# A change to a kernel

A Trainium2 kernel in Tile for eight cores. Each change is traced through the code before it is run; then its result is given, and at the end why.

## The inputs

From the reference program:

~~~python
kernel_name = 'mk_conv_seq_d1_conv_nchw256_8f67ee'
_drawn_inputs = setup_float32
def setup_float32(seed: int = 0):
    np.random.seed(seed)
    _w = jnp.asarray
    def _rec_inputs():
        import jax
        import jax.numpy as jnp
        _gk = jax.random.key(0)
        x = 7.22e-05 + 1 * jax.random.normal(jax.random.fold_in(_gk, 1), (32, 256, 32, 32), jnp.float32)
        return x
    x = _rec_inputs()
    def _L0_conv_setup():
        import jax, jax.numpy as jnp
        import numpy as np
        GROUPS = 8
        EPS = 1e-05
        def _group_norm(x, w, b):
            B, C, H, W = x.shape
            xr = x.reshape(B, GROUPS, C // GROUPS, H, W)
            mean = xr.mean(axis=(2, 3, 4), keepdims=True)
            var = xr.var(axis=(2, 3, 4), keepdims=True)
            h = (xr - mean) * jax.lax.rsqrt(var + EPS)
            h = h.reshape(B, C, H, W)
            return h * w[None, :, None, None] + b[None, :, None, None]
        key = jax.random.key(0)
        ks = jax.random.split(key, 4)
        B, C, H, W = (32, 256, 32, 32)
        x = jax.random.normal(ks[0], (B, C, H, W), dtype=jnp.float32)
        norm_w = jnp.ones((C,), dtype=jnp.float32)
        norm_b = jnp.zeros((C,), dtype=jnp.float32)
        qkv_w = jax.random.normal(ks[1], (3 * C, C), dtype=jnp.float32) * (1.0 / np.sqrt(C))
        qkv_b = jnp.zeros((3 * C,), dtype=jnp.float32)
        proj_w = jax.random.normal(ks[2], (C, C), dtype=jnp.float32) * (1.0 / np.sqrt(C))
        proj_b = jnp.zeros((C,), dtype=jnp.float32)
        return {'x': x, 'norm_w': norm_w, 'norm_b': norm_b, 'qkv_w': qkv_w, 'qkv_b': qkv_b, 'proj_w': proj_w, 'proj_b': proj_b}
    _L0_conv_all = _L0_conv_setup()
    _L0_conv_in = {k: v for k, v in _L0_conv_all.items() if k in ('norm_w', 'norm_b', 'qkv_w', 'qkv_b', 'proj_w', 'proj_b', )}
    del _L0_conv_all
    return {
        "x": x,
        "L0_conv_norm_w": _L0_conv_in["norm_w"],
        "L0_conv_norm_b": _L0_conv_in["norm_b"],
        "L0_conv_qkv_w": _L0_conv_in["qkv_w"],
        "L0_conv_qkv_b": _L0_conv_in["qkv_b"],
        "L0_conv_proj_w": _L0_conv_in["proj_w"],
        "L0_conv_proj_b": _L0_conv_in["proj_b"],
    }
def setup_float32(seed=0):
    import zlib
    import numpy as np
    out = dict(_drawn_inputs(seed))
    spreads = {'L0_conv_norm_w': (1.0, 0.2),
     'L0_conv_norm_b': (0.0, 0.1),
     'L0_conv_qkv_b': (0.0, 0.1),
     'L0_conv_proj_b': (0.0, 0.1)}
    factors = {}
    for name, (base, spread) in spreads.items():
        noise = np.random.default_rng([zlib.crc32(name.encode()), seed]).standard_normal(out[name].shape)
        drawn = base * np.exp(spread * noise) if base else spread * noise
        out[name] = jnp.asarray(drawn.astype(out[name].dtype))
    for name, factor in factors.items():
        out[name] = (out[name] * factor).astype(out[name].dtype)
    return out
def setup_inputs():
    return {k: jnp.asarray(v).astype(jnp.bfloat16) for k, v in setup_float32(0).items()}
~~~

## The kernel

This version passes the check below.

~~~python
import itertools
from concourse import mybir
from concourse import bass
from concourse.libnrt import PhysicalAddress, get_dma_mask_from_physical, logical_to_physical_core_id
from concourse.masks import make_identity
BF = mybir.dt.bfloat16
F32 = mybir.dt.float32
ALU = mybir.AluOpType
ACTF = mybir.ActivationFunctionType
ENG = mybir.EngineType
NB = 4
BLOCKS = [(b, q, 512) for b in range(NB - 1) for q in (0, 512)]
BLOCKS += [(NB - 1, q, 256) for q in range(0, 1024, 256)]
NCH = len(BLOCKS)
LN_SAFE = 40.0
def input_shard_spec():
    return {}
def target_of(arm):
    rank = arm.logical % 8
    pa = PhysicalAddress.from_phys(
        logical_to_physical_core_id(arm.logical - rank, arm.node_id_4), node_id=arm.node_id_4
    )
    return rank, pa
def kernel(tc, ins, outs):
    nc = tc.nc
    x = ins["x"].rearrange("b c h w -> b c (h w)")
    out = outs[0].rearrange("b c h w -> b c (h w)")
    with (
        tc.sbuf_pool(name="big", bufs=1) as big,
        tc.sbuf_pool(name="work", bufs=2) as work,
        tc.psum_pool(name="ps", bufs=2) as ps,
        tc.manual_schedule(engines={ENG.PE, ENG.Activation, ENG.DVE, ENG.Pool, ENG.SP}),
    ):
        land = [big.tile([128, 2, 7, nq], BF, name=f"land{n}") for n, (_, _, nq) in enumerate(BLOCKS)]
        xt = [big.tile([128, 2, 1024], BF, name=f"xt{b}") for b in range(NB)]
        wqkv = big.tile([128, 6, 256], BF, name="wqkv")
        wp = big.tile([128, 2, 256], BF, name="wp")
        vrow = big.tile([14, 128], BF, name="vrow")
        nc.scalar.preload_act_table_set("natural_log_exp_and_others")
        for arm in tc.SwitchCoreId([ENG.SP, ENG.Activation], n=128):
            src = x[arm.logical % 8 * NB].rearrange("(h p) n -> p h n", p=128)
            nc.sync.dma_start(out=xt[0][:, 0:1], in_=src[:, 0:1])
            nc.scalar.dma_start(out=xt[0][:, 1:2], in_=src[:, 1:2])
        nc.scalar.dma_start(out=wqkv[:], in_=ins["L0_conv_qkv_w"].rearrange("(t p) c -> p t c", p=128))
        nc.scalar.dma_start(out=wp[:], in_=ins["L0_conv_proj_w"].rearrange("(t p) c -> p t c", p=128))
        r0 = 0
        for nm, n in (("L0_conv_norm_w", 2), ("L0_conv_norm_b", 2), ("L0_conv_qkv_b", 6), ("L0_conv_proj_b", 2)):
            nc.sync.dma_start(out=vrow[r0:r0 + n, :], in_=ins[nm].rearrange("(t p) -> t p", p=128))
            r0 += n
        warm = big.tile([128, 512], BF, name="warm")
        nc.vector.memset(warm[:], 0.0)
        ident = big.tile([128, 128], BF, name="ident")
        make_identity(nc, ident[:])
        G = big.tile([128, 128], F32, name="G")
        nc.vector.memset(G[:], 0.0)
        for g in range(4):
            nc.vector.memset(G[32 * g:32 * g + 32, 32 * g:32 * g + 32], 1.0 / 32)
        ones = big.tile([128, 128], BF, name="ones")
        nc.gpsimd.memset(ones[:], 1.0)
        spare = work.tile([128, 8, 512], BF, name="P", tag="P")
        junk = spare[:, 0:2, :].rearrange("p a n -> p (a n)")
        mine = big.tile([128, NCH], F32, name="mine")
        flags = big.tile([128, 7, NCH], F32, name="flags")
        nc.gpsimd.memset(flags[:], 0.0)
        def mm_tile(dt=F32, n=512):
            return ps.tile([128, n], dt, name="mm", tag="mm", bufs=4)
        def sp_tile(dt=F32, n=2 * 512):
            return ps.tile([128, n], dt, name="sp", tag="sp", bufs=2)
        wps = sp_tile(F32, 512)
        def warm_up(k):
            for _ in range(k):
                nc.tensor.matmul(wps[:], lhsT=warm[:, 0:128], rhs=warm[:], start=True, stop=True)
        warm_up(9)
        M32 = big.tile([128, 2, 256], F32, name="M32")
        Mbf = big.tile([128, 2, 256], BF, name="Mbf")
        W32 = big.tile([128, 2, 256], F32, name="W32")
        Wbf = big.tile([128, 2, 256], BF, name="Wbf")
        wpT = big.tile([128, 2, 256], BF, name="wpT")
        vec = big.tile([128, 12], F32, name="vec")
        vecb = big.tile([128, 12], BF, name="vecb")
        cst = big.tile([128, 4], F32, name="cst")
        vt = [big.tile([128, 8, 256], BF, name=f"vt{i}") for i in range(2)]
        state = [dict() for _ in range(NB)]
        late = []
        def flush():
            todo = sorted(late, key=lambda t: t[0])
            late.clear()
            for _, f in todo:
                f()
        def stats_dve(b, h):
            s = state[b]
            if "mv" not in s:
                s["mv"] = work.tile([128, 2, 2], F32, name="mv", tag="mv")
            st = work.tile([128, 2, 6], F32, name="st", tag="st")
            ag = work.tile([128, 2], F32, name="ag", tag="ag")
            for i in range(2):
                nc.vector.bn_stats(st[:, i, :], xt[b][:, h, i * 512:(i + 1) * 512])
            nc.vector.bn_aggr(ag[:], st[:].rearrange("p a s -> p (a s)"))
            nc.vector.tensor_copy(s["mv"][:, 0, h:h + 1], ag[:, 0:1])
            nc.vector.scalar_tensor_tensor(s["mv"][:, 1, h:h + 1], ag[:, 0:1], ag[:, 0:1], ag[:, 1:2],
                                           op0=ALU.mult, op1=ALU.add)
        def stats_act(b, h):
            s = state[b]
            if "mv" not in s:
                s["mv"] = work.tile([128, 2, 2], F32, name="mv", tag="mv")
            nc.scalar.activation(junk, xt[b][:, h, :], ACTF.Identity, scale=1.0 / 1024,
                                 accum_out=s["mv"][:, 0, h:h + 1])
            nc.scalar.activation(junk, xt[b][:, h, :], ACTF.Square, scale=1.0 / 32,
                                 accum_out=s["mv"][:, 1, h:h + 1])
        def group(b):
            s = state[b]
            gps = mm_tile(F32, 4)
            nc.tensor.matmul(gps[:], lhsT=G[:], rhs=s["mv"][:].rearrange("p s h -> p (s h)"), start=True, stop=True)
            v2 = work.tile([128, 2], F32, name="v2", tag="v2")
            r = work.tile([128, 2], F32, name="r", tag="r")
            a = work.tile([128, 2], F32, name="a", tag="a")
            gm = work.tile([128, 2], F32, name="gm", tag="gm")
            mb = work.tile([128, 2], BF, name="mb", tag="mb")
            nc.vector.tensor_copy(gm[:], gps[:, 0:2])
            nc.vector.tensor_mul(v2[:], gm[:], gm[:])
            nc.vector.scalar_tensor_tensor(v2[:], gps[:, 2:4], 1e-5, v2[:], op0=ALU.add, op1=ALU.subtract)
            nc.scalar.activation(v2[:], v2[:], ACTF.Ln)
            nc.scalar.activation(r[:], v2[:], ACTF.Exp, scale=-0.5)
            nc.gpsimd.tensor_copy(mb[:], gm[:])
            nc.gpsimd.tensor_tensor(a[:], r[:], vec[:, 0:2], op=ALU.mult)
            s.update(r=r, a=a, mb=mb)
        def scale_one(b, key, src):
            s = state[b]
            s[key] = dst = work.tile([128, 2, 256], BF, name=key, tag=key)
            if key == "Mb" or b == 0:
                nc.vector.tensor_scalar_mul(dst[:, 0, :], src[:, 0, :], s["r"][:, 0:1])
                if b or key == "Wb":
                    nc.vector.tensor_scalar_mul(dst[:, 1, :], src[:, 1, :], s["r"][:, 1:2])
                else:
                    nc.scalar.activation(dst[:, 1, :], src[:, 1, :], ACTF.Identity, scale=s["r"][:, 1:2])
            else:
                for h in range(2):
                    nc.gpsimd.tensor_scalar_mul(dst[:, h, :], src[:, h, :], s["r"][:, h:h + 1])
        def offset(b, key, w, k):
            s = state[b]
            ups = mm_tile(F32, 2)
            for h in range(2):
                for c in range(2):
                    nc.tensor.matmul(ups[:, h:h + 1], lhsT=s[w][:, c, h * 128:(h + 1) * 128],
                                     rhs=s["mb"][:, c:c + 1], start=(c == 0), stop=(c == 1))
            s[key] = u = work.tile([128, 2], F32, name=key, tag=key, bufs=3)
            nc.vector.tensor_sub(u[:], cst[:, 2 * k:2 * k + 2], ups[:])
            if k == 0:
                nc.vector.tensor_mul(u[:], u[:], s["a"][:])
        def proj_t(b, q, h):
            s = state[b]
            if "t" not in s:
                s["t"] = work.tile([128, 2, 1024], BF, name="t", tag="t")
            p = mm_tile()
            for c in range(2):
                nc.tensor.matmul(p[:], lhsT=s["Mb"][:, c, h * 128:(h + 1) * 128],
                                 rhs=xt[b][:, c, q * 512:(q + 1) * 512], start=(c == 0), stop=(c == 1))
            return p
        def evac_t(b, q, h, p):
            s = state[b]
            dst = s["t"][:, h, q * 512:(q + 1) * 512]
            if h:
                nc.vector.tensor_scalar(dst, p[:], s["a"][:, h:h + 1], s["ut"][:, h:h + 1],
                                        op0=ALU.mult, op1=ALU.add)
            else:
                nc.scalar.activation(dst, p[:], ACTF.Identity, scale=s["a"][:, h:h + 1], bias=s["ut"][:, h:h + 1])
        def proj_v(b, j):
            s = state[b]
            p = mm_tile()
            for jj in range(2):
                for c in range(2):
                    nc.tensor.matmul(p[:, jj * 256:(jj + 1) * 256],
                                     lhsT=xt[b][:, c, (2 * j + jj) * 128:(2 * j + jj + 1) * 128],
                                     rhs=s["Wb"][:, c, :], start=(c == 0), stop=(c == 1))
            dst = vt[b % 2][:, 2 * j:2 * j + 2, :]
            copy = nc.vector.tensor_copy if j % 2 else nc.scalar.copy
            late.append((0, lambda: copy(dst, p[:].rearrange("p (j n) -> p j n", j=2))))
        blk = [dict() for _ in range(NCH)]
        def scores(n):
            b, q0, nq = BLOCKS[n]
            s = state[b]
            P = work.tile([128, 8, nq], BF, name="P", tag="P")
            A = work.tile([128, 2, nq], BF, name="A", tag="A")
            D = work.tile([128, nq], BF, name="D", tag="D")
            blk[n].update(P=P, D=D)
            def add(k):
                if k == 1:
                    nc.vector.tensor_add(A[:], P[:, 0:2, :], P[:, 2:4, :])
                else:
                    nc.vector.tensor_add(A[:], A[:], P[:, 2 * k:2 * k + 2, :])
                if k == 3:
                    nc.vector.tensor_add(D[:], A[:, 0, :], A[:, 1, :])
            g = 1024 // nq
            for k in range(8 // g):
                sp = sp_tile()
                for jj in range(g):
                    j = g * k + jj
                    for c in range(2):
                        nc.tensor.matmul(sp[:, jj * nq:(jj + 1) * nq], lhsT=xt[b][:, c, j * 128:(j + 1) * 128],
                                         rhs=s["t"][:, c, q0:q0 + nq], start=(c == 0), stop=(c == 1))
                flush()
                nc.scalar.activation(P[:, g * k:g * k + g, :], sp[:].rearrange("p (j n) -> p j n", j=g),
                                     ACTF.Exp, scale=1.0 / 16)
                for m in range(g * k // 2, g * (k + 1) // 2):
                    if m:
                        late.append((1, lambda m=m: add(m)))
                yield
        def attend(n, cc):
            b, q0, nq = BLOCKS[n]
            P, D = blk[n]["P"], blk[n]["D"]
            og = work.tile([128, 2, nq], BF, name="og", tag="og", bufs=3)
            rz = work.tile([128, 512], F32, name="rz", tag="rz")
            blk[n]["og"] = og
            def invert(zb):
                ln = work.tile([128, 512], F32, name="ln", tag="ln")
                nc.scalar.activation(ln[:, 0:nq], zb[:, 0:nq], ACTF.Ln)
                nc.scalar.activation(rz[:, 0:nq], ln[:, 0:nq], ACTF.Exp, scale=-1.0)
                late.append((3, lambda: nc.vector.tensor_reduce(
                    mine[:, n:n + 1], ln[:, 0:nq], axis=mybir.AxisListType.X, op=ALU.max, apply_absolute_value=True)))
            def finish(h, p):
                o = work.tile([128, 512], F32, name="o", tag="o")
                nc.vector.tensor_mul(o[:, 0:nq], p[:, 0:nq], rz[:, 0:nq])
                nc.vector.scalar_tensor_tensor(og[:, h, :], o[:, 0:nq], state[b]["uo"][:, h:h + 1],
                                               xt[b][:, h, q0:q0 + nq], op0=ALU.add, op1=ALU.add)
                ship(n, h, cc)
            for h in range(2):
                p = mm_tile()
                for jq in range(2):
                    for j in range(4 * jq, 4 * jq + 4):
                        nc.tensor.matmul(p[:, 0:nq], lhsT=vt[b % 2][:, j, h * 128:(h + 1) * 128], rhs=P[:, j, :],
                                         start=(j == 0), stop=(j == 7))
                    if h == 0 and jq == 1:
                        zb = mm_tile()
                        nc.tensor.matmul(zb[:, 0:nq], lhsT=ones[:], rhs=D[:], start=True, stop=True)
                        late.append((0, lambda zb=zb: invert(zb)))
                    if jq == 1:
                        late.append((2, lambda h=h, p=p: finish(h, p)))
                    yield
        def ship(n, h, cc):
            b, q0, nq = BLOCKS[n]
            og, sem = blk[n]["og"], cc.sems[2 * n + h]
            nc.sync.dma_start(out=out[b, h * 128:(h + 1) * 128, q0:q0 + nq], in_=og[:, h, :])
            for arm in tc.SwitchCoreId([ENG.Pool, ENG.SP], n=128):
                rank, pa = target_of(arm)
                if rank:
                    cc.remote_dma(
                        land[n][:, h, rank - 1], og[:, h, :], remote_sem=sem, pid=pa.pnc, routing_id=pa.rid,
                        dma_engine_mask=get_dma_mask_from_physical(arm.pa.phys, pa.phys),
                    )
                else:
                    if n + h == 0:
                        cc.wait_entry_barrier(synchronizes=[*(t[:] for t in land), flags[:]])
                    tot = 0
                    for r in range(1, 8):
                        src = logical_to_physical_core_id(arm.logical + r, arm.node_id_4)
                        tot += get_dma_mask_from_physical(src, arm.pa.phys).bit_count()
                    cc.wait_inc(sem, tot, acquire=[land[n][:, h]])
                    dst = out.rearrange("(r b) (h p) n -> b h p r n", b=NB, p=128)
                    nc.sync.dma_start(out=dst[b, h, :, 1:8, q0:q0 + nq], in_=land[n][:, h])
        def ship_flags(cc):
            for arm in tc.SwitchCoreId([ENG.Pool], n=128):
                rank, pa = target_of(arm)
                if rank:
                    cc.remote_dma(
                        flags[:, rank - 1], mine[:], remote_sem=cc.sems[2 * NCH], pid=pa.pnc, routing_id=pa.rid,
                        dma_engine_mask=get_dma_mask_from_physical(arm.pa.phys, pa.phys),
                    )
                else:
                    tot = 0
                    for r in range(1, 8):
                        src = logical_to_physical_core_id(arm.logical + r, arm.node_id_4)
                        tot += get_dma_mask_from_physical(src, arm.pa.phys).bit_count()
                    cc.wait_inc(cc.sems[2 * NCH], tot, acquire=[flags[:]])
        def run(*streams):
            todo = [[0, k, g] for k, g in streams]
            while todo:
                st = min(todo, key=lambda t: (t[0] + 0.5) / t[1])
                st[0] += 1
                if next(st[2], "end") == "end" or st[0] == st[1]:
                    for _ in st[2]:
                        pass
                    todo.remove(st)
        with tc.collective(replica_groups=[list(range(8))], shared_outs=[*(t[:] for t in land), flags[:]], sems=2 * NCH + 1) as cc:
            stats_act(0, 0)
            stats_dve(0, 1)
            for b in range(1, NB):
                nc.vector.memset(xt[b][:, 0:2, 0:1], 0.0)
            for arm in tc.SwitchCoreId([ENG.SP], n=128):
                for b in range(1, NB):
                    nc.sync.dma_start(out=xt[b][:], in_=x[arm.logical % 8 * NB + b].rearrange("(h p) n -> p h n", p=128))
            mps = sp_tile(F32, 512)
            for h in range(2):
                for o in range(2):
                    nc.tensor.matmul(mps[:, h * 256:(h + 1) * 256], lhsT=wqkv[:, o, h * 128:(h + 1) * 128],
                                     rhs=wqkv[:, 2 + o, :], start=(o == 0), stop=(o == 1))
            vps = mm_tile(BF, 16)
            nc.tensor.transpose(vps[:, 0:12], vrow[0:12, :], ident[0:12, 0:12])
            nc.vector.tensor_copy(vec[:], vps[:, 0:12])
            nc.gpsimd.tensor_copy(vecb[:], vec[:])
            for h in range(2):
                nc.scalar.activation(M32[:, h, :], mps[:, h * 256:(h + 1) * 256], ACTF.Identity, scale=vec[:, h:h + 1])
            group(0)
            tps = mm_tile(BF)
            for o in range(2):
                for t in range(2):
                    nc.tensor.transpose(tps[:, o * 256 + t * 128:o * 256 + (t + 1) * 128],
                                        wp[:, t, o * 128:(o + 1) * 128], ident[:])
            warm_up(3)
            nc.vector.tensor_copy(Mbf[:], mps[:, 0:512].rearrange("p (h n) -> p h n", h=2))
            scale_one(0, "Mb", M32)
            p00 = proj_t(0, 0, 0)
            p01 = proj_t(0, 0, 1)
            cps = ps.tile([128, 4], F32, name="sp", tag="sp", bufs=2)
            for h in range(2):
                hs = slice(h * 128, (h + 1) * 128)
                for o in range(2):
                    nc.tensor.matmul(cps[:, h:h + 1], lhsT=wqkv[:, 2 + o, hs], rhs=vecb[:, 4 + o:5 + o],
                                     start=(o == 0), stop=False)
                for c in range(2):
                    nc.tensor.matmul(cps[:, h:h + 1], lhsT=Mbf[:, c, hs], rhs=vecb[:, 2 + c:3 + c],
                                     start=False, stop=(c == 1))
            nc.vector.tensor_copy(cst[:, 0:2], cps[:, 0:2])
            offset(0, "ut", "Mb", 0)
            evac_t(0, 0, 0, p00)
            evac_t(0, 0, 1, p01)
            nc.vector.tensor_copy(wpT[:], tps[:].rearrange("p (h n) -> p h n", h=2))
            p10 = proj_t(0, 1, 0)
            p11 = proj_t(0, 1, 1)
            evac_t(0, 1, 0, p10)
            gw = mm_tile()
            for h in range(2):
                for o in range(2):
                    nc.tensor.matmul(gw[:, h * 256:(h + 1) * 256], lhsT=wqkv[:, 4 + o, h * 128:(h + 1) * 128],
                                     rhs=wpT[:, o, :], start=(o == 0), stop=(o == 1))
            for h in range(2):
                nc.vector.tensor_scalar_mul(W32[:, h, :], gw[:, h * 256:(h + 1) * 256], vec[:, h:h + 1])
            scale_one(0, "Wb", W32)
            evac_t(0, 1, 1, p11)
            nc.vector.tensor_copy(Wbf[:], gw[:].rearrange("p (h n) -> p h n", h=2))
            def const_v():
                cps = mm_tile(F32, 2)
                for h in range(2):
                    hs = slice(h * 128, (h + 1) * 128)
                    for o in range(2):
                        nc.tensor.matmul(cps[:, h:h + 1], lhsT=wpT[:, o, hs], rhs=vecb[:, 8 + o:9 + o],
                                         start=(o == 0), stop=False)
                    for c in range(2):
                        nc.tensor.matmul(cps[:, h:h + 1], lhsT=Wbf[:, c, hs], rhs=vecb[:, 2 + c:3 + c],
                                         start=False, stop=(c == 1))
                nc.vector.tensor_add(cst[:, 2:4], cps[:], vec[:, 10:12])
                offset(0, "uo", "Wb", 1)
                yield
            def stats(b):
                for h in range(2):
                    stats_dve(b, h)
                    yield
            def pause():
                yield
            def scales(b):
                group(b)
                yield
                scale_one(b, "Mb", M32)
                scale_one(b, "Wb", W32)
                yield
            def make_t(b):
                for q in range(2):
                    for h in range(2):
                        if q + h == 0:
                            p = proj_t(b, 0, 0)
                            offset(b, "ut", "Mb", 0)
                        else:
                            p = proj_t(b, q, h)
                        late.append((0, lambda q=q, h=h, p=p: evac_t(b, q, h, p)))
                        yield
            def make_v(b):
                for j in range(4):
                    proj_v(b, j)
                    if b and j == 1:
                        offset(b, "uo", "Wb", 1)
                    yield
            def s_len(n):
                return 8 * BLOCKS[n][2] // 1024
            for n in range(NCH):
                b, q0, nq = BLOCKS[n]
                streams = [(s_len(n), scores(n))]
                if n:
                    streams.append((4, attend(n - 1, cc)))
                if n == 0:
                    streams.append((5, itertools.chain(make_v(0), const_v())))
                    streams.append((3, itertools.chain(pause(), stats(1))))
                elif n == 1:
                    streams.append((6, itertools.chain(scales(1), make_t(1))))
                elif q0 == 0:
                    streams.append((4, make_v(b)))
                    if b + 1 < NB:
                        streams.append((4, itertools.chain(stats(b + 1), scales(b + 1))))
                elif q0 == 512 and b + 1 < NB:
                    streams.append((4, make_t(b + 1)))
                run(*streams)
            flush()
            for k in range(4):
                if k == 0:
                    tail = attend(NCH - 1, cc)
                next(tail)
                flush()
            ship_flags(cc)
            top = big.tile([128, 2], F32, name="top")
            safe = big.tile([128, 1], mybir.dt.int32, name="safe")
            nc.vector.tensor_reduce(top[:, 0:1], flags[:].rearrange("p r k -> p (r k)"), axis=mybir.AxisListType.X, op=ALU.max)
            nc.vector.tensor_reduce(top[:, 1:2], mine[:], axis=mybir.AxisListType.X, op=ALU.max)
            nc.vector.tensor_scalar(safe[:], top[:, 0:1], top[:, 1:2], LN_SAFE, op0=ALU.max, op1=ALU.is_le)
        def redo(b):
            xf = xt[0]
            nc.sync.dma_start(out=xf[:], in_=x[bass.ds(b, 1)].rearrange("o (h p) n -> p (o h) n", p=128))
            k = 0
            s = state[0] = dict()
            for h in range(2):
                stats_dve(k, h)
            group(k)
            scale_one(k, "Mb", M32)
            scale_one(k, "Wb", W32)
            offset(k, "ut", "Mb", 0)
            offset(k, "uo", "Wb", 1)
            for q in range(2):
                for h in range(2):
                    evac_t(k, q, h, proj_t(k, q, h))
            for j in range(4):
                proj_v(k, j)
                flush()
            with tc.For_i(0, 1024, 128) as q0:
                qs = bass.ds(q0, 128)
                sp = sp_tile()
                for g in range(2):
                    for c in range(2):
                        nc.tensor.matmul(sp[:, g * 512:(g + 1) * 512], lhsT=s["t"][:, c, qs],
                                         rhs=xf[:, c, g * 512:(g + 1) * 512], start=(c == 0), stop=(c == 1))
                m = work.tile([128, 1], F32, name="m", tag="m")
                z = work.tile([128, 1], F32, name="z", tag="z")
                nc.vector.tensor_reduce(m[:], sp[:], axis=mybir.AxisListType.X, op=ALU.max)
                nc.vector.tensor_scalar_mul(m[:], m[:], -1.0 / 16)
                both = work.tile([128, 8, 512], BF, name="P", tag="P")
                P = both[:, 0:2, :].rearrange("p a n -> p (a n)")
                PT = both[:, 2:4, :].rearrange("p a n -> p (a n)")
                nc.scalar.activation(P, sp[:], ACTF.Exp, scale=1.0 / 16, bias=m[:], accum_out=z[:])
                nc.vector.reciprocal(z[:], z[:])
                nc.vector.tensor_scalar_mul(P, P, z[:])
                pp = sp_tile(BF, 1024)
                for j in range(8):
                    nc.tensor.transpose(pp[:, j * 128:(j + 1) * 128], P[:, j * 128:(j + 1) * 128], ident[:])
                nc.scalar.copy(PT, pp[:])
                og = work.tile([128, 2, 128], BF, name="og", tag="og", bufs=3)
                for h in range(2):
                    av = mm_tile()
                    for j in range(8):
                        nc.tensor.matmul(av[:, 0:128], lhsT=vt[k % 2][:, j, h * 128:(h + 1) * 128],
                                         rhs=PT[:, j * 128:(j + 1) * 128], start=(j == 0), stop=(j == 7))
                    nc.vector.scalar_tensor_tensor(og[:, h, :], av[:, 0:128], s["uo"][:, h:h + 1], xf[:, h, qs],
                                                   op0=ALU.add, op1=ALU.add)
                nc.sync.dma_start(out=out[bass.ds(b, 1), :, qs].rearrange("o (h p) n -> p (o h) n", p=128), in_=og[:])
        ok = nc.values_load(safe[0:1, 0:1], min_val=0, max_val=1)
        with tc.If(ok == 0, preferred_fallthrough_block=False):
            with tc.For_i(0, NB * 8, 1) as b:
                redo(b)
~~~

## The check

Each version is built for the chip and then run in the instruction-level simulator with its race detector on. The run must end, and the outputs must be finite and agree with the reference within bounds. A version can fail by a data race, a semaphore race, a deadlock, NaN or inf, wrong values, a read of memory that it has not written, or a refusal by the build. The simulator fills memory that was never written with NaN and refuses most reads of bytes that still belong to an earlier tile. Tile gives a tile its slot at its first write; tiles of one tag take their slots in the order in which the code first writes them, while other ready work may be reordered; a deadlock over slots is found when the kernel is built.

## Change 1, to the kernel above

~~~diff
--- before.py
+++ after.py
@@ -12,6 +12,7 @@
 BLOCKS = [(b, q, 512) for b in range(NB - 1) for q in (0, 512)]
 BLOCKS += [(NB - 1, q, 256) for q in range(0, 1024, 256)]
 NCH = len(BLOCKS)
+CHUNKS = [c for n, (b, _, _) in enumerate(BLOCKS) for c in ([(n, (0, 1))] if b < NB - 1 else [(n, (0,)), (n, (1,))])]
 LN_SAFE = 40.0
 def input_shard_spec():
     return {}
@@ -31,7 +32,7 @@
         tc.psum_pool(name="ps", bufs=2) as ps,
         tc.manual_schedule(engines={ENG.PE, ENG.Activation, ENG.DVE, ENG.Pool, ENG.SP}),
     ):
-        land = [big.tile([128, 2, 7, nq], BF, name=f"land{n}") for n, (_, _, nq) in enumerate(BLOCKS)]
+        land = [big.tile([128, 7, 2, nq] if b < NB - 1 else [128, 2, 7, nq], BF, name=f"land{n}") for n, (b, _, nq) in enumerate(BLOCKS)]
         xt = [big.tile([128, 2, 1024], BF, name=f"xt{b}") for b in range(NB)]
         wqkv = big.tile([128, 6, 256], BF, name="wqkv")
         wp = big.tile([128, 2, 256], BF, name="wp")
@@ -40,7 +41,8 @@
         for arm in tc.SwitchCoreId([ENG.SP, ENG.Activation], n=128):
             src = x[arm.logical % 8 * NB].rearrange("(h p) n -> p h n", p=128)
             nc.sync.dma_start(out=xt[0][:, 0:1], in_=src[:, 0:1])
-            nc.scalar.dma_start(out=xt[0][:, 1:2], in_=src[:, 1:2])
+            for i in range(2):
+                nc.scalar.dma_start(out=xt[0][:, 1:2, i * 512:(i + 1) * 512], in_=src[:, 1:2, i * 512:(i + 1) * 512])
         nc.scalar.dma_start(out=wqkv[:], in_=ins["L0_conv_qkv_w"].rearrange("(t p) c -> p t c", p=128))
         nc.scalar.dma_start(out=wp[:], in_=ins["L0_conv_proj_w"].rearrange("(t p) c -> p t c", p=128))
         r0 = 0
@@ -124,18 +126,16 @@
             nc.gpsimd.tensor_copy(mb[:], gm[:])
             nc.gpsimd.tensor_tensor(a[:], r[:], vec[:, 0:2], op=ALU.mult)
             s.update(r=r, a=a, mb=mb)
-        def scale_one(b, key, src):
+        def scale_one(b, key, src, urgent=False):
             s = state[b]
             s[key] = dst = work.tile([128, 2, 256], BF, name=key, tag=key)
-            if key == "Mb" or b == 0:
-                nc.vector.tensor_scalar_mul(dst[:, 0, :], src[:, 0, :], s["r"][:, 0:1])
-                if b or key == "Wb":
-                    nc.vector.tensor_scalar_mul(dst[:, 1, :], src[:, 1, :], s["r"][:, 1:2])
+            for h in range(2):
+                if urgent:
+                    nc.vector.tensor_scalar(dst[:, h, :], src[:, h, :], s["r"][:, h:h + 1], vec[:, h:h + 1],
+                                            op0=ALU.mult, op1=ALU.mult)
                 else:
-                    nc.scalar.activation(dst[:, 1, :], src[:, 1, :], ACTF.Identity, scale=s["r"][:, 1:2])
-            else:
-                for h in range(2):
-                    nc.gpsimd.tensor_scalar_mul(dst[:, h, :], src[:, h, :], s["r"][:, h:h + 1])
+                    eng = nc.vector if key == "Mb" else nc.gpsimd
+                    eng.tensor_scalar_mul(dst[:, h, :], src[:, h, :], s["a"][:, h:h + 1])
         def offset(b, key, w, k):
             s = state[b]
             ups = mm_tile(F32, 2)
@@ -222,47 +222,55 @@
                 nc.vector.tensor_mul(o[:, 0:nq], p[:, 0:nq], rz[:, 0:nq])
                 nc.vector.scalar_tensor_tensor(og[:, h, :], o[:, 0:nq], state[b]["uo"][:, h:h + 1],
                                                xt[b][:, h, q0:q0 + nq], op0=ALU.add, op1=ALU.add)
-                ship(n, h, cc)
+                hs = next(hs for m, hs in CHUNKS if m == n and h in hs)
+                if h == hs[-1]:
+                    ship(n, hs, cc)
+            last = n == NCH - 1
             for h in range(2):
                 p = mm_tile()
                 for jq in range(2):
                     for j in range(4 * jq, 4 * jq + 4):
                         nc.tensor.matmul(p[:, 0:nq], lhsT=vt[b % 2][:, j, h * 128:(h + 1) * 128], rhs=P[:, j, :],
                                          start=(j == 0), stop=(j == 7))
-                    if h == 0 and jq == 1:
+                    if (h, jq) == ((1, 0) if last else (0, 1)):
                         zb = mm_tile()
                         nc.tensor.matmul(zb[:, 0:nq], lhsT=ones[:], rhs=D[:], start=True, stop=True)
                         late.append((0, lambda zb=zb: invert(zb)))
                     if jq == 1:
                         late.append((2, lambda h=h, p=p: finish(h, p)))
                     yield
-        def ship(n, h, cc):
+        def ship(n, hs, cc):
             b, q0, nq = BLOCKS[n]
-            og, sem = blk[n]["og"], cc.sems[2 * n + h]
-            nc.sync.dma_start(out=out[b, h * 128:(h + 1) * 128, q0:q0 + nq], in_=og[:, h, :])
+            og, sem = blk[n]["og"], cc.sems[CHUNKS.index((n, hs))]
+            h0, h1 = hs[0], hs[-1] + 1
+            whole = len(hs) == 2
+            nc.sync.dma_start(out=out[b, h0 * 128:h1 * 128, q0:q0 + nq].rearrange("(h p) n -> p h n", p=128),
+                              in_=og[:, h0:h1, :])
             for arm in tc.SwitchCoreId([ENG.Pool, ENG.SP], n=128):
                 rank, pa = target_of(arm)
                 if rank:
                     cc.remote_dma(
-                        land[n][:, h, rank - 1], og[:, h, :], remote_sem=sem, pid=pa.pnc, routing_id=pa.rid,
+                        land[n][:, rank - 1] if whole else land[n][:, h0, rank - 1],
+                        og[:] if whole else og[:, h0, :], remote_sem=sem, pid=pa.pnc, routing_id=pa.rid,
                         dma_engine_mask=get_dma_mask_from_physical(arm.pa.phys, pa.phys),
                     )
                 else:
-                    if n + h == 0:
+                    if n == 0:
                         cc.wait_entry_barrier(synchronizes=[*(t[:] for t in land), flags[:]])
                     tot = 0
                     for r in range(1, 8):
                         src = logical_to_physical_core_id(arm.logical + r, arm.node_id_4)
                         tot += get_dma_mask_from_physical(src, arm.pa.phys).bit_count()
-                    cc.wait_inc(sem, tot, acquire=[land[n][:, h]])
+                    cc.wait_inc(sem, tot, acquire=[land[n][:] if whole else land[n][:, h0]])
                     dst = out.rearrange("(r b) (h p) n -> b h p r n", b=NB, p=128)
-                    nc.sync.dma_start(out=dst[b, h, :, 1:8, q0:q0 + nq], in_=land[n][:, h])
+                    for h in hs:
+                        nc.sync.dma_start(out=dst[b, h, :, 1:8, q0:q0 + nq], in_=land[n][:, :, h] if whole else land[n][:, h])
         def ship_flags(cc):
             for arm in tc.SwitchCoreId([ENG.Pool], n=128):
                 rank, pa = target_of(arm)
                 if rank:
                     cc.remote_dma(
-                        flags[:, rank - 1], mine[:], remote_sem=cc.sems[2 * NCH], pid=pa.pnc, routing_id=pa.rid,
+                        flags[:, rank - 1], mine[:], remote_sem=cc.sems[len(CHUNKS)], pid=pa.pnc, routing_id=pa.rid,
                         dma_engine_mask=get_dma_mask_from_physical(arm.pa.phys, pa.phys),
                     )
                 else:
@@ -270,7 +278,7 @@
                     for r in range(1, 8):
                         src = logical_to_physical_core_id(arm.logical + r, arm.node_id_4)
                         tot += get_dma_mask_from_physical(src, arm.pa.phys).bit_count()
-                    cc.wait_inc(cc.sems[2 * NCH], tot, acquire=[flags[:]])
+                    cc.wait_inc(cc.sems[len(CHUNKS)], tot, acquire=[flags[:]])
         def run(*streams):
             todo = [[0, k, g] for k, g in streams]
             while todo:
@@ -280,7 +288,7 @@
                     for _ in st[2]:
                         pass
                     todo.remove(st)
-        with tc.collective(replica_groups=[list(range(8))], shared_outs=[*(t[:] for t in land), flags[:]], sems=2 * NCH + 1) as cc:
+        with tc.collective(replica_groups=[list(range(8))], shared_outs=[*(t[:] for t in land), flags[:]], sems=len(CHUNKS) + 1) as cc:
             stats_act(0, 0)
             stats_dve(0, 1)
             for b in range(1, NB):
@@ -293,24 +301,19 @@
                 for o in range(2):
                     nc.tensor.matmul(mps[:, h * 256:(h + 1) * 256], lhsT=wqkv[:, o, h * 128:(h + 1) * 128],
                                      rhs=wqkv[:, 2 + o, :], start=(o == 0), stop=(o == 1))
+            nc.scalar.copy(M32[:], mps[:, 0:512].rearrange("p (h n) -> p h n", h=2))
             vps = mm_tile(BF, 16)
             nc.tensor.transpose(vps[:, 0:12], vrow[0:12, :], ident[0:12, 0:12])
             nc.vector.tensor_copy(vec[:], vps[:, 0:12])
             nc.gpsimd.tensor_copy(vecb[:], vec[:])
-            for h in range(2):
-                nc.scalar.activation(M32[:, h, :], mps[:, h * 256:(h + 1) * 256], ACTF.Identity, scale=vec[:, h:h + 1])
+            nc.gpsimd.tensor_copy(Mbf[:], M32[:])
             group(0)
             tps = mm_tile(BF)
             for o in range(2):
                 for t in range(2):
                     nc.tensor.transpose(tps[:, o * 256 + t * 128:o * 256 + (t + 1) * 128],
                                         wp[:, t, o * 128:(o + 1) * 128], ident[:])
-            warm_up(3)
-            nc.vector.tensor_copy(Mbf[:], mps[:, 0:512].rearrange("p (h n) -> p h n", h=2))
-            scale_one(0, "Mb", M32)
-            p00 = proj_t(0, 0, 0)
-            p01 = proj_t(0, 0, 1)
-            cps = ps.tile([128, 4], F32, name="sp", tag="sp", bufs=2)
+            cps = mm_tile(F32, 2)
             for h in range(2):
                 hs = slice(h * 128, (h + 1) * 128)
                 for o in range(2):
@@ -319,24 +322,27 @@
                 for c in range(2):
                     nc.tensor.matmul(cps[:, h:h + 1], lhsT=Mbf[:, c, hs], rhs=vecb[:, 2 + c:3 + c],
                                      start=False, stop=(c == 1))
-            nc.vector.tensor_copy(cst[:, 0:2], cps[:, 0:2])
+            warm_up(2)
+            nc.vector.tensor_copy(wpT[:], tps[:].rearrange("p (h n) -> p h n", h=2))
+            nc.vector.tensor_copy(cst[:, 0:2], cps[:])
+            scale_one(0, "Mb", M32, True)
             offset(0, "ut", "Mb", 0)
+            p00 = proj_t(0, 0, 0)
+            p01 = proj_t(0, 0, 1)
             evac_t(0, 0, 0, p00)
             evac_t(0, 0, 1, p01)
-            nc.vector.tensor_copy(wpT[:], tps[:].rearrange("p (h n) -> p h n", h=2))
-            p10 = proj_t(0, 1, 0)
-            p11 = proj_t(0, 1, 1)
-            evac_t(0, 1, 0, p10)
             gw = mm_tile()
             for h in range(2):
                 for o in range(2):
                     nc.tensor.matmul(gw[:, h * 256:(h + 1) * 256], lhsT=wqkv[:, 4 + o, h * 128:(h + 1) * 128],
                                      rhs=wpT[:, o, :], start=(o == 0), stop=(o == 1))
-            for h in range(2):
-                nc.vector.tensor_scalar_mul(W32[:, h, :], gw[:, h * 256:(h + 1) * 256], vec[:, h:h + 1])
-            scale_one(0, "Wb", W32)
+            p10 = proj_t(0, 1, 0)
+            p11 = proj_t(0, 1, 1)
+            nc.vector.tensor_copy(W32[:], gw[:].rearrange("p (h n) -> p h n", h=2))
+            evac_t(0, 1, 0, p10)
+            scale_one(0, "Wb", W32, True)
             evac_t(0, 1, 1, p11)
-            nc.vector.tensor_copy(Wbf[:], gw[:].rearrange("p (h n) -> p h n", h=2))
+            nc.gpsimd.tensor_copy(Wbf[:], W32[:])
             def const_v():
                 cps = mm_tile(F32, 2)
                 for h in range(2):
@@ -382,6 +388,8 @@
                 return 8 * BLOCKS[n][2] // 1024
             for n in range(NCH):
                 b, q0, nq = BLOCKS[n]
+                if n == 2:
+                    flush()
                 streams = [(s_len(n), scores(n))]
                 if n:
                     streams.append((4, attend(n - 1, cc)))
@@ -389,7 +397,7 @@
                     streams.append((5, itertools.chain(make_v(0), const_v())))
                     streams.append((3, itertools.chain(pause(), stats(1))))
                 elif n == 1:
-                    streams.append((6, itertools.chain(scales(1), make_t(1))))
+                    streams.append((7, itertools.chain(pause(), scales(1), make_t(1))))
                 elif q0 == 0:
                     streams.append((4, make_v(b)))
                     if b + 1 < NB:
~~~

### Trace

1. The hunks in order:
   - `CHUNKS`: new list pairing each block with the halves it ships.
   - `land`: blocks with b < 3 become [128,7,2,nq].
   - `xt[0][:, 1:2]`: loaded by two half-row DMAs on the scalar queue.
   - `scale_one`: scales by `a`, or by `r` and `vec` when urgent.
   - `attend`/`finish`: ships per chunk; `zb` moves for the last block.
   - `ship`, `ship_flags`, `sems=`: semaphore index, remote shapes, receive DMAs.
   - Prologue: `M32`, `Mbf`, `W32`, `Wbf` are unscaled copies; `cps` moves from tag sp to tag mm; the PE order changes; `warm_up(2)`.
   - Block loop: a `flush()` at n == 2, and a `pause()` with count 7 at n == 1.

2. `CHUNKS` count. Blocks 0..5 have b < 3, giving six entries (n,(0,1)). Blocks 6..9 give two each, eight entries. That is 14, so `sems=len(CHUNKS) + 1` gives 15, and the flags use index 14. `CHUNKS.index((0,(0,1)))` is 0, `(6,(0,))` is 6, and `(9,(1,))` is 13. Each semaphore has one `wait_inc`, and no index repeats, so the waits do not share increments.

3. Do the remote shapes agree? For n = 0, `land[0][:, rank - 1]` is [128,2,512] and `og[:]` is [128,2,512]. For n = 6, `land[6][:, h0, rank - 1]` is [128,256], as is `og[:, h0, :]`. On receipt, `land[n][:, :, h]` is [128,7,512], against `dst[b, h, :, 1:8, q0:q0+512]`, also [128,7,512]. The split form `land[n][:, h]` is [128,7,256]. `acquire` names exactly the region read afterwards. Bytes per partition of `land` are the same product as before. `n == 0` reaches the entry barrier once, because chunk 0 ships only at h = 1. The local store uses `out[b, 0:256, ...]` as [128,2,512], or one half as [128,1,256]. All of these match.

4. The split load covers columns 0..511 and 512..1023 of half 1. `stats_dve(0, 1)` reads both, and both are written before it. The dependencies come from tile access history, so each read waits for its writer.

5. Arithmetic of the scales. Before, Mb = (M·w)·r. Now `M32` is M and the factor is `a`, written in `group` as `tensor_tensor(a[:], r[:], vec[:, 0:2], op=ALU.mult)`, or `r` then `vec` in the urgent form. `vec[:, h:h+1]` for h = 0, 1 are the norm_w columns. The product is the same. For W, `W32` holds raw gw, `Wb` receives the same factor, and `Wbf` is raw gw as before. In `redo`, `group(k)` sets `a` before `scale_one`. Both pointer scalars are fp32, so they share a dtype, as the Trainium skill's "DVE: scalar operands, raw-bit mode, write accounting and state across instructions" requires of a pair. The new Pool copies read `M32` and `W32` in SBUF, never PSUM.

6. Could the mm slots (4) close a cycle in the prologue? First writes are vps, gps, tps, cps, ups, p00, p01, gw, p10, p11.
   - ups needs vps freed by the `vec` copy.
   - p00 needs gps freed by `group`'s vector ops.
   - p01 needs tps freed by the `wpT` copy, which now precedes `scale_one`.
   - gw needs cps freed by the `cst` copy.
   - p10 needs ups freed by `tensor_sub`.
   - p11 needs p00 or p01 freed by the `evac_t` calls traced before it.

   On PE, cps waits for `Mbf` (Pool), which waits for `M32` (ACT), which waits for mps. ACT reaches the `M32` copy right after `stats_act`. DVE reaches the `cst` copy after `wpT`, whose transposes precede cps on PE. No edge points backwards. In tag sp, wps and mps hold the two slots until the first scores tiles, after their last uses.

7. Each cps column is its own group: h = 0 starts and completes four matmuls before h = 1 starts. That start clears the bank's bits but not its data, so column 0 stays intact.

8. Stream at n == 1: one `pause` yield, two from `scales` and four from `make_t` make 7, equal to the count. The added `flush()` before block 2 only runs queued work earlier. `group(1)` still follows `stats(1)`, which ran in block 0.

9. `attend` for n < 9: `last` is false, so `zb` is built at (h, jq) = (0, 1), and `invert` is queued with priority 0. `finish(0)` enters the same queue with priority 2 before the same yield. Any flush sorts `invert` first, so `rz` is written before `tensor_mul(o, p, rz)`.

10. `attend` for n = 9: does `invert` still precede `finish(0)`? The tail loop is unchanged: `for k in range(4)`, each trip doing `next(tail)` and then `flush()`. By hand:
    - k = 0: h = 0, jq = 0. Four matmuls are issued and nothing is queued. The flush is empty.
    - k = 1: h = 0, jq = 1. The condition `(h, jq) == ((1, 0) if last else (0, 1))` compares (0,1) with (1,0) and is false, so there is no `zb` and no `invert`. Then `if jq == 1: late.append((2, ... finish(h, p)))` queues finish(0). After the yield, `flush()` runs it.
    - k = 2: h = 1, jq = 0. Only now is `zb` built; `invert` is queued and flushed.
    - k = 3: h = 1, jq = 1. finish(1) runs with a valid `rz`.

11. At k = 1, `finish(0, p)` issues `nc.vector.tensor_mul(o[:, 0:nq], p[:, 0:nq], rz[:, 0:nq])`. This `rz` is the tile made by attend(9): `rz = work.tile([128, 512], F32, name="rz", tag="rz")`. Its only writer is the `Exp` activation in `invert`, traced at k = 2. Could an earlier flush or another stream have run `invert` for n = 9? attend(9) is created only in the tail, at `if k == 0: tail = attend(NCH - 1, cc)`, and the block loop stops at attend(8). Could dependency tracking reorder the pair? The read is traced before the write, so the later write is ordered behind the read rather than ahead of it. The multiply therefore reads a tile with no written bytes. Its storage, if any, belonged to attend(7)'s `rz` or is not yet assigned.

12. The remaining piece of the tail: `D` for block 9 comes from the queued `add(3)`, run by the `flush()` before the tail loop, so `zb` itself reads written data. PSUM at k = 2 holds p for h = 0 and 1 plus `zb`, within four slots.

13. Weighing. The semaphore renumbering, the chunk shapes, the factor moved into `a` and the prologue's slot order all hold. The fault is in the last block: half 0 of block 9 is normalised before its reciprocal exists. It happens on every core and every schedule, because it is fixed by trace order. Wrong values or NaN would follow only if the read were allowed. The forecast is that the read of unwritten `rz` is refused first.

Verdict before the run: it reads memory that it has not written, or goes out of bounds (chance of passing: 3 in 100).

### Result

The version read memory that it had not written, or went out of bounds.

~~~text
concourse.bass_interp.WorkerFailure: Worker process crashed during simulation: 2 (exit code 1), 3 (exit code 1), 4 (exit code 1), 5 (exit code 1), 6 (exit code 1), 7 (exit code 1), 8 (exit code 1)
Worker 2 raised RuntimeError: Attempt to read data for sbuf tensor rz_3796 (id: 174) accessed memory that's potentially conflicting with
- rz_2941 (line 212, id: 157)
(The other workers' errors are in this exception's `raised`, and on stderr.)
~~~

## Trying a fix

Steps 10 and 11 found this. Worker 2 names `rz_3796` (id 174), block 9's `rz`, read before `invert` writes it; `rz_2941` (line 212, id 157) is an earlier `rz`, likely attend(7)'s. The repair must queue `finish(0)` beside `invert`, keeping the late `zb`.

~~~diff
--- before.py
+++ after.py
@@ -227,6 +227,8 @@
                     ship(n, hs, cc)
             last = n == NCH - 1
+            pair = []
             for h in range(2):
                 p = mm_tile()
+                pair.append(p)
                 for jq in range(2):
                     for j in range(4 * jq, 4 * jq + 4):
@@ -237,5 +239,7 @@
                         nc.tensor.matmul(zb[:, 0:nq], lhsT=ones[:], rhs=D[:], start=True, stop=True)
                         late.append((0, lambda zb=zb: invert(zb)))
-                    if jq == 1:
+                        if last:
+                            late.append((2, lambda: finish(0, pair[0])))
+                    if jq == 1 and (h or not last):
                         late.append((2, lambda h=h, p=p: finish(h, p)))
                     yield
~~~

At k = 2 the flush sorts `invert` before `finish(0)`, so `rz` is written first; k = 3 runs `finish(1)` and the queued maximum into `mine`. Both halves still ship once, in order. Half 0's `p` lives one trip longer, but three mm tiles fit four slots. The remaining risk is a fault in the chunked remote traffic or prologue that the early read hid; the trace argues against one. Chance of passing: 89 in 100.

The patched version passed the check.

The run confirms that `rz` is written before `finish(0)` reads it and that the check finds no second fault; it does not show behaviour on a chip, where the patched version was not run. The patch cures the fault and keeps the late `zb`, the chunks and the new prologue. It gives up only half 0's earlier finish and shipment in block 9, one tail trip later. No other printed place needs mending.

## Why change 1 failed

The deciding rule is that a priority sorts callbacks only inside one flush, as the sort in `flush()` shows. Before the change, `if h == 0 and jq == 1` queued `invert` in the same trip in which `if jq == 1` queued `finish(0)`, so producer and consumer met in one flush, with keys 0 and 2. By the code, a chip would be harmed too: half 0 of block 9 would be scaled by stale bytes (not run).

The trace in hindsight. The forecast was right, by the real cause. Step 10 decided it by walking the four tail trips, and step 11 confirmed that `invert` is the only writer of this `rz`. Recounted: 6 + 8 = 14 chunks and 15 semaphores, flags at index 14; ten first writes over four mm slots; 1 + 2 + 4 = 7 yields. Step 11 left open whether the storage was attend(7)'s or unassigned; the message names an older `rz` tile but not its block. The patched version's pass shows that the chunks, the semaphore indices and the new prologue raise no error in the check. No step rested on left-out lines.

To carry over. When a producer queued as a deferred callback moves to a later step in one special case, walk that case flush by flush and check that every consumer queued beside it moves too. A priority orders callbacks only inside one flush.
